# A change to a kernel

A Trainium2 kernel in Tile. Each change is traced through the code before it is run; then its result is given, and at the end why.

## The inputs

From the reference program:

~~~python
kernel_name = 'mk_conv_preact_d2_conv_nhwc32_825e79'
~~~

The reference program's inputs, by name, type and shape:

~~~text
x: float32 [16, 256, 32, 32]
L0_conv_pos_embedding: float32 [1, 1024, 256]
L0_conv_w_qkv: float32 [256, 384]
L0_conv_w_out: float32 [128, 256]
L0_conv_b_out: float32 [256]
L0_conv_w_ff1: float32 [256, 128]
L0_conv_b_ff1: float32 [128]
L0_conv_w_ff2: float32 [128, 256]
L0_conv_b_ff2: float32 [256]
L0_conv_g1: float32 [256]
L0_conv_beta1: float32 [256]
L0_conv_g2: float32 [256]
L0_conv_beta2: float32 [256]
L1_conv_rel_h: float32 [1, 256, 1, 32]
L1_conv_rel_w: float32 [1, 256, 32, 1]
L1_conv_gate_w: float32 [256, 256, 3]
L1_conv_gate_b: float32 [256]
L1_conv_in_proj_w: float32 [1024, 256]
L1_conv_conv_w: float32 [512, 1, 4]
L1_conv_conv_b: float32 [512]
L1_conv_x_proj_w: float32 [144, 512]
L1_conv_dt_proj_w: float32 [512, 16]
L1_conv_dt_proj_b: float32 [512]
L1_conv_A_log: float32 [512, 64]
L1_conv_D: float32 [512]
L1_conv_out_proj_w: float32 [256, 512]
~~~

## The kernel

This version passes the check below.

~~~python
from contextlib import ExitStack
from itertools import chain
import concourse.bass as bass
import concourse.tile as tile
from concourse import mybir
from concourse._compat import with_exitstack
from concourse.bass import ds, ts
from concourse.masks import make_identity
F32 = mybir.dt.float32
AF = mybir.ActivationFunctionType
ALU = mybir.AluOpType
AX = mybir.AxisListType
PSUM = bass.MemoryType.PSUM
DRAM = bass.MemoryType.DRAM
P = 128
C = 256
KC = C // P
L = 1024
HL = 512
NG = 16
HEADS, DH = 4, 32
INNER = HEADS * DH
NJ = L // P
DI = 512
ND = DI // P
NS = 64
RANK = 16
CONV = 4
_COLS = {}
_n = 0
for _name, _w in (
    ("b_out", KC), ("b_ff2", KC), ("g1", KC), ("beta1", KC), ("g2", KC), ("beta2", KC),
    ("b_ff1", 1), ("conv_b", ND), ("dt_b", ND), ("D", ND),
    ("conv_w", ND * CONV), ("rel_h", KC * 32), ("rel_w", KC * 32), ("A_log", ND * NS),
):
    _COLS[_name] = (_n, _w)
    _n += _w
NV = _n
@with_exitstack
def attention_then_scan_kernel(
    ctx: ExitStack,
    tc: tile.TileContext,
    x: bass.AP,
    pos: bass.AP,
    w_qk: bass.AP,
    w_v: bass.AP,
    w_out: bass.AP,
    w_ff1: bass.AP,
    w_ff2: bass.AP,
    w_gate: bass.AP,
    w_in: bass.AP,
    w_x: bass.AP,
    w_dt: bass.AP,
    w_o: bass.AP,
    gate_bias: bass.AP,
    vecs: bass.AP,
    out: bass.AP,
):
    nc = tc.nc
    B = x.shape[0]
    def pool(name, bufs, **kw):
        return ctx.enter_context(tc.tile_pool(name=name, bufs=bufs, **kw))
    const = pool("const", 1)
    xres = pool("xres", 2)
    xpads = pool("xpads", 2)
    wide = pool("wide", 10)
    upool = pool("upool", 2 * ND)
    dtp = pool("dtp", 1)
    dels = pool("dels", 2)
    half = pool("half", 4)
    ptp = pool("ptp", 3)
    small = pool("small", 2)
    scan = pool("scan", 2)
    bcd = pool("bcd", 2, space=DRAM)
    mm = pool("mm", 3, space=PSUM)
    accp = pool("accp", 1, space=PSUM)
    yps = pool("yps", 1, space=PSUM)
    vec = const.tile([P, NV], F32, name="vec")
    nc.sync.dma_start(vec, vecs)
    def col(name, i=0, n=1):
        o, w = _COLS[name]
        assert i + n <= w
        return vec[:, o + i : o + i + n]
    def weight(name, src, k):
        t = const.tile([P, k, src.shape[-1]], F32, name=name)
        nc.sync.dma_start(t, src.rearrange("(k p) e -> p k e", p=P))
        return t
    wqk_s = weight("wqk_s", w_qk, KC)
    wv_s = weight("wv_s", w_v, KC)
    wout_s = weight("wout_s", w_out, 1)
    wff1_s = weight("wff1_s", w_ff1, KC)
    wff2_s = weight("wff2_s", w_ff2, 1)
    win_s = weight("win_s", w_in, KC)
    wx_s = weight("wx_s", w_x, ND)
    wo_s = weight("wo_s", w_o, ND)
    wg_s = const.tile([P, KC, 3, C], F32, name="wg_s")
    nc.sync.dma_start(wg_s, w_gate.rearrange("(k p) t o -> p k t o", p=P))
    wdt_s = const.tile([RANK, DI], F32, name="wdt_s")
    nc.sync.dma_start(wdt_s, w_dt)
    gate_b = const.tile([P, HL], F32, name="gate_b")
    for q in range(2):
        nc.sync.dma_start(gate_b[:, ts(q, C)], gate_bias.partition_broadcast(P))
    ident = const.tile([P, P], F32, name="ident")
    make_identity(nc, ident)
    avg = const.tile([P, P], F32, name="avg")
    nc.vector.memset(avg, 1.0 / C)
    eps = const.tile([P, 1], F32, name="eps")
    nc.vector.memset(eps, 1e-5)
    a_neg = const.tile([P, ND * NS], F32, name="a_neg")
    nc.scalar.activation(a_neg, col("A_log", 0, ND * NS), AF.Exp)
    nc.vector.tensor_scalar(a_neg, a_neg, -1.0, None, ALU.mult)
    def psum(name, dims=P):
        return mm.tile([P, HL], F32, name=name, tag="mm")[:dims]
    def work(name, n=L):
        return wide.tile([P, L + 2 + CONV], F32, name=name, tag="wide")[:, :n]
    def hwork(name):
        return half.tile([P, HL], F32, name=name, tag="half")
    def hs(h):
        return ts(h, HL)
    def grouped(ap):
        return ap.rearrange("p (h g t) -> p h g t", g=NG, t=2)
    def over_group(s):
        return s.unsqueeze(1).unsqueeze(3).to_broadcast([P, L // (2 * NG), NG, 2])
    def group_norm(src, dst):
        def mean_of(parts, name):
            s = small.tile([P, KC, NG], F32, name=f"{name}_s", tag=f"{name}_s")
            for k in range(KC):
                view = parts[k].rearrange("p (h g t) -> p g h t", g=NG, t=2)
                nc.vector.tensor_reduce(s[:, k, :], view, AX.XY, ALU.add)
            m = psum(f"{name}_ps")[:, :NG]
            for k in range(KC):
                nc.tensor.matmul(m, avg, s[:, k, :], start=(k == 0), stop=(k == KC - 1))
            return m
        per = C / (C * L / NG)
        m = mean_of(src, "gn_m")
        mean = small.tile([P, NG], F32, name="gn_mean", tag="gn_mean")
        nc.vector.tensor_scalar(mean, m, per, None, ALU.mult)
        yield
        sq = []
        for k in range(KC):
            nc.vector.tensor_tensor(
                grouped(dst[k]), grouped(src[k]), over_group(mean), ALU.subtract
            )
            q = work("gn_sq")
            nc.scalar.activation(q, dst[k], AF.Square)
            sq.append(q)
            yield
        v = mean_of(sq, "gn_v")
        rstd = small.tile([P, NG], F32, name="gn_rstd", tag="gn_rstd")
        nc.scalar.activation(rstd, v, AF.Ln, bias=eps, scale=per)
        nc.scalar.activation(rstd, rstd, AF.Exp, scale=-0.5)
        yield
        for k in range(KC):
            nc.vector.tensor_tensor(
                grouped(dst[k]), grouped(dst[k]), over_group(rstd), ALU.mult
            )
            yield
    def layer_norm(src, dst, g, b):
        for h in range(2):
            m = psum("ln_m")
            for k in range(KC):
                nc.tensor.matmul(m, avg, src[k][:, hs(h)], start=(k == 0), stop=(k == KC - 1))
            v = psum("ln_v")
            for k in range(KC):
                d = dst[k][:, hs(h)]
                nc.vector.tensor_tensor(d, src[k][:, hs(h)], m, ALU.subtract)
                q = hwork("ln_sq")
                nc.scalar.activation(q, d, AF.Square)
                nc.tensor.matmul(v, avg, q, start=(k == 0), stop=(k == KC - 1))
            r = hwork("ln_r")
            nc.scalar.activation(r, v, AF.Ln, bias=eps)
            nc.scalar.activation(r, r, AF.Exp, scale=-0.5)
            yield
            for k in range(KC):
                d = dst[k][:, hs(h)]
                nc.vector.scalar_tensor_tensor(d, d, col(g, k), r, ALU.mult, ALU.mult)
                nc.vector.tensor_scalar(d, d, col(b, k), None, ALU.add)
            yield
    state = [dict() for _ in range(B)]
    def attention_layer(b):
        X = xres.tile([P, KC, L], F32, name="X", tag="X")
        state[b]["X"] = X
        nc.gpsimd.dma_start(X, x[b].rearrange("(k p) l -> p k l", p=P))
        tok = []
        for k in range(KC):
            t = work("tok")
            nc.gpsimd.dma_start(t, pos[ts(k, P), :])
            tok.append(t)
        yield
        xs = [X[:, k, :] for k in range(KC)]
        gn = [work("gn") for _ in range(KC)]
        yield from group_norm(xs, gn)
        for k in range(KC):
            nc.vector.tensor_tensor(tok[k], tok[k], gn[k], ALU.add)
        yield
        xn = [work("xn") for _ in range(KC)]
        yield from layer_norm(tok, xn, "g1", "beta1")
        vv = []
        for g in range(2):
            t = work("vv").rearrange("p (j h e) -> p j h e", j=NJ // 2, h=HEADS)
            nc.gpsimd.memset(t[:, :, :, DH:], 1.0)
            ps = psum("v_ps").rearrange("p (j e) -> p j e", j=NJ // 2)
            for j in range(NJ // 2):
                for k in range(KC):
                    nc.tensor.matmul(
                        ps[:, j, :], xn[k][:, ts(g * (NJ // 2) + j, P)], wv_s[:, k, :],
                        start=(k == 0), stop=(k == KC - 1),
                    )
            nc.scalar.copy(t[:, :, :, :DH], ps.rearrange("p j (h d) -> p j h d", h=HEADS))
            vv.append(t)
            yield
        def query_key(h):
            qa, ka = work("qa"), work("ka")
            for hf in range(2):
                ps = psum("qk_ps", 2 * DH)
                for k in range(KC):
                    nc.tensor.matmul(
                        ps, wqk_s[:, k, ts(h, 2 * DH)], xn[k][:, hs(hf)],
                        start=(k == 0), stop=(k == KC - 1),
                    )
                nc.scalar.activation(qa[:DH, hs(hf)], ps[:DH], AF.Copy, scale=DH**-0.5)
                nc.scalar.copy(ka[:DH, hs(hf)], ps[DH:])
            nc.gpsimd.memset(ka[DH : DH + 1], 1.0)
            return qa, ka
        ao = sums = None
        for h in range(HEADS):
            qa, ka = query_key(h)
            yield
            mx = small.tile([P, NJ, 2], F32, name="mx", tag="mx")
            for c in range(NJ):
                for hf in range(2):
                    s = psum("s_ps")
                    nc.tensor.matmul(
                        s, qa[:DH, ts(c, P)], ka[:DH, hs(hf)], start=True, stop=True
                    )
                    nc.vector.tensor_reduce(mx[:, c, hf : hf + 1], s, AX.X, ALU.max)
                yield
            neg = small.tile([P, NJ], F32, name="neg", tag="neg")
            nc.vector.tensor_reduce(neg, mx, AX.X, ALU.max, negate=True)
            for hf in range(2):
                row = psum("row_ps", 1)
                for c in range(NJ // 2):
                    i = hf * (NJ // 2) + c
                    nc.tensor.matmul(
                        row[:, ts(c, P)], neg[:, i : i + 1], ident, start=True, stop=True
                    )
                nc.scalar.copy(qa[DH : DH + 1, hs(hf)], row)
            yield
            if h == 0:
                ao, sums = work("ao"), work("sums")
            for hf in range(2):
                av = accp.tile([P, HL], F32, name="av", tag="av")[: 2 * DH]
                for j in range(NJ):
                    s = psum("st_ps")
                    nc.tensor.matmul(
                        s, ka[: DH + 1, ts(j, P)], qa[: DH + 1, hs(hf)], start=True, stop=True
                    )
                    pt = ptp.tile([P, HL], F32, name="pt", tag="pt")
                    nc.scalar.activation(pt, s, AF.Exp)
                    nc.tensor.matmul(
                        av, vv[j // (NJ // 2)][:, j % (NJ // 2), h, :], pt,
                        start=(j == 0), stop=(j == NJ - 1),
                    )
                    if j % 2:
                        yield
                nc.scalar.copy(ao[ts(h, DH), hs(hf)], av[:DH])
                nc.scalar.copy(sums[ts(h, DH), hs(hf)], av[DH:])
            yield
        for hf in range(2):
            nc.vector.reciprocal(sums[:, hs(hf)], sums[:, hs(hf)])
            nc.vector.tensor_tensor(ao[:, hs(hf)], ao[:, hs(hf)], sums[:, hs(hf)], ALU.mult)
            for k in range(KC):
                ps = psum("o_ps")
                nc.tensor.matmul(ps, wout_s[:, 0, ts(k, P)], ao[:, hs(hf)], start=True, stop=True)
                t = tok[k][:, hs(hf)]
                nc.vector.scalar_tensor_tensor(t, ps, col("b_out", k), t, ALU.add, ALU.add)
            yield
        xn = [work("xn2") for _ in range(KC)]
        yield from layer_norm(tok, xn, "g2", "beta2")
        for k in range(KC):
            nc.gpsimd.tensor_tensor(xs[k], xs[k], tok[k], ALU.add)
        hdn = work("hdn")
        for hf in range(2):
            ps = psum("f1_ps")
            for k in range(KC):
                nc.tensor.matmul(
                    ps, wff1_s[:, k, :], xn[k][:, hs(hf)], start=(k == 0), stop=(k == KC - 1)
                )
            nc.scalar.activation(hdn[:, hs(hf)], ps, AF.Gelu, bias=col("b_ff1"))
        for hf in range(2):
            for k in range(KC):
                ps = psum("f2_ps")
                nc.tensor.matmul(ps, wff2_s[:, 0, ts(k, P)], hdn[:, hs(hf)], start=True, stop=True)
                t = xs[k][:, hs(hf)]
                nc.vector.scalar_tensor_tensor(t, ps, col("b_ff2", k), t, ALU.add, ALU.add)
            yield
    def scan_inputs(b):
        X = state[b]["X"]
        xp = xpads.tile([P, KC, L + 2], F32, name="xp", tag="xp")
        state[b]["xp"] = xp
        nc.gpsimd.memset(xp[:, :, 0:1], 0.0)
        nc.gpsimd.memset(xp[:, :, L + 1 : L + 2], 0.0)
        body = [xp[:, k, 1 : L + 1] for k in range(KC)]
        yield from group_norm([X[:, k, :] for k in range(KC)], body)
        for k in range(KC):
            v = body[k].rearrange("p (i j) -> p i j", j=32)
            rh = col("rel_h", 32 * k, 32).unsqueeze(1).to_broadcast([P, 32, 32])
            rw = col("rel_w", 32 * k, 32).unsqueeze(2).to_broadcast([P, 32, 32])
            nc.vector.tensor_tensor(v, v, rh, ALU.add)
            nc.vector.tensor_tensor(v, v, rw, ALU.add)
            yield
        us = []
        for d in range(ND):
            up = work("up", L + CONV - 1)
            nc.gpsimd.memset(up[:, : CONV - 1], 0.0)
            u = upool.tile([P, L], F32, name="u", tag="u")
            last = d * CONV + CONV - 1
            for hf in range(2):
                ps = psum("u_ps")
                for k in range(KC):
                    nc.tensor.matmul(
                        ps, win_s[:, k, ts(d, P)], body[k][:, hs(hf)],
                        start=(k == 0), stop=(k == KC - 1),
                    )
                nc.scalar.copy(up[:, ds(CONV - 1 + hf * HL, HL)], ps)
                nc.scalar.activation(
                    u[:, hs(hf)], ps, AF.Identity,
                    bias=col("conv_b", d), scale=col("conv_w", last),
                )
            yield
            for t in range(CONV - 1):
                nc.vector.scalar_tensor_tensor(
                    u, up[:, t : t + L], col("conv_w", d * CONV + t), u, ALU.mult, ALU.add
                )
            us.append(u)
            yield
        for u in us:
            nc.scalar.activation(u, u, AF.Silu)
        yield
        dt = dtp.tile([RANK, L], F32, name="dt", tag="dt")
        bc = work("bc")
        for hf in range(2):
            for dst, lo, n in ((dt, 0, RANK), (bc, RANK, 2 * NS)):
                ps = psum("x_ps", n)
                for d in range(ND):
                    nc.tensor.matmul(
                        ps, wx_s[:, d, lo : lo + n], us[d][:, hs(hf)],
                        start=(d == 0), stop=(d == ND - 1),
                    )
                nc.scalar.copy(dst[:, hs(hf)], ps)
            yield
        rows = bcd.tile([2 * NS, L], F32, name="rows", tag="rows")
        nc.gpsimd.dma_start(rows, bc)
        state[b].update(us=us, dt=dt, rows=rows)
        yield
    def deltas(b, d):
        delta = dels.tile([P, L], F32, name="delta", tag="delta", bufs=2)
        for hf in range(2):
            ps = psum("d_ps")
            nc.tensor.matmul(
                ps, wdt_s[:, ts(d, P)], state[b]["dt"][:, hs(hf)], start=True, stop=True
            )
            o = delta[:, hs(hf)]
            e, s, l = hwork("sp_e"), hwork("sp_s"), hwork("sp_l")
            nc.scalar.activation(e, ps, AF.Abs, bias=col("dt_b", d))
            nc.scalar.activation(e, e, AF.Exp, scale=-1.0)
            nc.vector.tensor_scalar(s, e, 1.0, None, ALU.add)
            nc.scalar.activation(l, s, AF.Ln)
            nc.vector.scalar_tensor_tensor(e, s, 1.0, e, ALU.subtract, ALU.subtract)
            nc.vector.tensor_tensor(l, l, e, ALU.subtract)
            nc.scalar.activation(o, ps, AF.Relu, bias=col("dt_b", d))
            nc.vector.tensor_tensor(o, o, l, ALU.add)
        du = dels.tile([P, L], F32, name="du", tag="du", bufs=2)
        nc.vector.tensor_tensor(du, delta, state[b]["us"][d], ALU.mult)
        return delta, du
    def scan_layer(b, side):
        us, rows = state[b]["us"], state[b]["rows"]
        for pair in range(ND // 2):
            blocks = (2 * pair, 2 * pair + 1)
            dd = [deltas(b, d) for d in blocks]
            ys = [yps.tile([P, L], F32, name="y", tag=f"y{i}") for i in range(2)]
            for n in range(NS):
                bt = scan.tile([P, L], F32, name="bt", tag="bt")
                ct = scan.tile([P, L], F32, name="ct", tag="ct")
                nc.sync.dma_start(bt, rows[n : n + 1].partition_broadcast(P))
                nc.sync.dma_start(ct, rows[NS + n : NS + n + 1].partition_broadcast(P))
                for i, d in enumerate(blocks):
                    delta, du = dd[i]
                    da = scan.tile([P, L], F32, name="da", tag="da")
                    at = d * NS + n
                    nc.scalar.activation(da, delta, AF.Exp, scale=a_neg[:, at : at + 1])
                    hh = scan.tile([P, L], F32, name="hh", tag="hh")
                    nc.vector.tensor_tensor(hh, du, bt, ALU.mult)
                    nc.vector.tensor_tensor_scan(hh, da, hh, 0.0, ALU.mult, ALU.add)
                    nc.vector.tensor_tensor(hh, hh, ct, ALU.mult)
                    for hf in range(2):
                        nc.tensor.matmul(
                            ys[i][:, hs(hf)], ident, hh[:, hs(hf)],
                            start=(n == 0), stop=(n == NS - 1),
                        )
                next(side, None)
            for i, d in enumerate(blocks):
                for hf in range(2):
                    u = us[d][:, hs(hf)]
                    nc.vector.scalar_tensor_tensor(
                        u, u, col("D", d), ys[i][:, hs(hf)], ALU.mult, ALU.add
                    )
            for d in blocks:
                for hf in range(2):
                    ps = psum("z_ps")
                    for k in range(KC):
                        nc.tensor.matmul(
                            ps, win_s[:, k, ds(DI + d * P, P)],
                            state[b]["xp"][:, k, ds(1 + hf * HL, HL)],
                            start=(k == 0), stop=(k == KC - 1),
                        )
                    z = hwork("z")
                    nc.scalar.activation(z, ps, AF.Silu)
                    u = us[d][:, hs(hf)]
                    nc.vector.tensor_tensor(u, u, z, ALU.mult)
    def gate_and_store(b):
        st = state[b]
        for o in range(KC):
            for hf in range(2):
                ps = psum("g_ps")
                for q in range(2):
                    first = o * HL + hf * 2 + q
                    for i in range(3 * KC):
                        k, t = divmod(i, 3)
                        nc.tensor.matmul(
                            ps[:, ts(q, C)], st["xp"][:, k, ds(first + t, P, 4)], wg_s[:, k, t, :],
                            start=(i == 0), stop=(i == 3 * KC - 1),
                        )
                g = hwork("g")
                nc.vector.tensor_tensor(g, ps, gate_b, ALU.add)
                nc.scalar.activation(g, g, AF.Sigmoid)
                ps = psum("m_ps")
                for q in range(2):
                    first = o * HL + hf * 2 + q
                    for d in range(ND):
                        nc.tensor.matmul(
                            ps[:, ts(q, C)], st["us"][d][:, ds(first, P, 4)], wo_s[:, d, :],
                            start=(d == 0), stop=(d == ND - 1),
                        )
                nc.vector.tensor_tensor(g, g, ps, ALU.mult)
                t = st["X"][:, o, hs(hf)]
                nc.gpsimd.tensor_tensor(t, t, g, ALU.add)
                yield
            nc.gpsimd.dma_start(out[b, ts(o, P), :], st["X"][:, o, :])
        st.clear()
    def prepare(b):
        return chain(attention_layer(b), scan_inputs(b))
    for _ in prepare(0):
        pass
    for b in range(B):
        parts = []
        if b > 0:
            parts.append(gate_and_store(b - 1))
        if b + 1 < B:
            parts.append(prepare(b + 1))
        side = chain(*parts)
        scan_layer(b, side)
        for _ in side:
            pass
    for _ in gate_and_store(B - 1):
        pass
def kernel(**inputs):
    import numpy as np
    import concourse.bacc as bacc
    from concourse.bass_utils import run_bass_kernel_spmd
    a0 = {k[8:]: np.asarray(v) for k, v in inputs.items() if k.startswith("L0_conv_")}
    a1 = {k[8:]: np.asarray(v) for k, v in inputs.items() if k.startswith("L1_conv_")}
    x = np.asarray(inputs["x"])
    B = x.shape[0]
    def by_part(v, k):
        return v.reshape(k, P, -1).transpose(1, 0, 2).reshape(P, -1)
    qkv = a0["w_qkv"].reshape(C, 3, HEADS, DH)
    parts = {
        "b_out": by_part(a0["b_out"], KC), "b_ff2": by_part(a0["b_ff2"], KC),
        "g1": by_part(a0["g1"], KC), "beta1": by_part(a0["beta1"], KC),
        "g2": by_part(a0["g2"], KC), "beta2": by_part(a0["beta2"], KC),
        "b_ff1": by_part(a0["b_ff1"], 1),
        "conv_b": by_part(a1["conv_b"], ND), "dt_b": by_part(a1["dt_proj_b"], ND),
        "D": by_part(a1["D"], ND), "conv_w": by_part(a1["conv_w"], ND),
        "rel_h": by_part(a1["rel_h"], KC), "rel_w": by_part(a1["rel_w"], KC),
        "A_log": by_part(a1["A_log"], ND),
    }
    arrays = {
        "x": x.reshape(B, C, L),
        "pos": a0["pos_embedding"][0].T,
        "w_qk": qkv[:, :2].transpose(0, 2, 1, 3).reshape(C, 2 * INNER),
        "w_v": qkv[:, 2].reshape(C, INNER),
        "w_out": a0["w_out"],
        "w_ff1": a0["w_ff1"],
        "w_ff2": a0["w_ff2"],
        "w_gate": a1["gate_w"].transpose(1, 2, 0),
        "w_in": a1["in_proj_w"].T,
        "w_x": a1["x_proj_w"].T,
        "w_dt": a1["dt_proj_w"].T,
        "w_o": a1["out_proj_w"].T,
        "gate_bias": a1["gate_b"][None],
        "vecs": np.concatenate([parts[n] for n in _COLS], axis=1),
    }
    arrays = {f"in_{k}_dram": np.ascontiguousarray(v) for k, v in arrays.items()}
    nc = bacc.Bacc("TRN2", target_bir_lowering=False, num_devices=1)
    args = [
        nc.dram_tensor(k, v.shape, mybir.dt.from_np(v.dtype), kind="ExternalInput").ap()
        for k, v in arrays.items()
    ]
    args.append(nc.dram_tensor("out_0_dram", (B, C, L), F32, kind="ExternalOutput").ap())
    with tile.TileContext(nc) as tc:
        attention_then_scan_kernel(tc, *args)
    r = run_bass_kernel_spmd(nc, [arrays], core_ids=[0])
    return r.results[0]["out_0_dram"].reshape(x.shape)
~~~

## The check

Each version is built for the chip and then run in the instruction-level simulator with its race detector on. The run must end, and the outputs must be finite and agree with the reference within bounds. A version can fail by a data race, a semaphore race, a deadlock, NaN or inf, wrong values, a read of memory that it has not written, or a refusal by the build. The simulator fills memory that was never written with NaN and refuses most reads of bytes that still belong to an earlier tile. Tile gives a tile its slot at its first write; tiles of one tag take their slots in the order in which the code first writes them, while other ready work may be reordered; a deadlock over slots is found when the kernel is built. The race detector takes semaphore waits and drains, with what follows from them, as order. Queue order serves between TensorE's matmuls and transposes, except in the row-tile case below; on another engine it does not order a compute instruction's write after an earlier compute instruction's read, whatever the distance. It also counts as data races, when nothing orders them, two engines on one PSUM bank and 32-partition quadrant, reads included; two matmuls from different row tiles of one tiling mode into one bank and quadrant; and two Pool instructions in which different Q7 cores both read or both write the same 16 partitions, the cores being counted from each operand's start partition. A wait on an engine's compute instruction covers its earlier compute instructions. Most reads of SBUF or PSUM bytes last written under another tensor's name are refused, padding included.

## Change 1, to the kernel above

~~~diff
--- before.py
+++ after.py
@@ -102,6 +102,13 @@
         nc.sync.dma_start(gate_b[:, ts(q, C)], gate_bias.partition_broadcast(P))
     ident = const.tile([P, P], F32, name="ident")
     make_identity(nc, ident)
+    fold = const.tile([P, 2, P], F32, name="fold")
+    nc.vector.memset(fold, 0.0)
+    for i in range(2):
+        for j in range(2):
+            nc.vector.tensor_copy(
+                fold[ts(j, 64), i, ts(i, 64)], ident[ts(j, 64), ts(j, 64)]
+            )
     avg = const.tile([P, P], F32, name="avg")
     nc.vector.memset(avg, 1.0 / C)
     eps = const.tile([P, 1], F32, name="eps")
@@ -209,62 +216,78 @@
             nc.scalar.copy(t[:, :, :, :DH], ps.rearrange("p j (h d) -> p j h d", h=HEADS))
             vv.append(t)
             yield
-        def query_key(h):
+        def query_key(pair):
             qa, ka = work("qa"), work("ka")
             for hf in range(2):
-                ps = psum("qk_ps", 2 * DH)
+                ps = psum("qk_ps")
                 for k in range(KC):
                     nc.tensor.matmul(
-                        ps, wqk_s[:, k, ts(h, 2 * DH)], xn[k][:, hs(hf)],
+                        ps, wqk_s[:, k, ts(pair, P)], xn[k][:, hs(hf)],
                         start=(k == 0), stop=(k == KC - 1),
                     )
-                nc.scalar.activation(qa[:DH, hs(hf)], ps[:DH], AF.Copy, scale=DH**-0.5)
-                nc.scalar.copy(ka[:DH, hs(hf)], ps[DH:])
-            nc.gpsimd.memset(ka[DH : DH + 1], 1.0)
+                for e in range(2):
+                    o = 2 * DH * e
+                    nc.scalar.activation(
+                        qa[o : o + DH, hs(hf)], ps[o : o + DH], AF.Copy, scale=DH**-0.5
+                    )
+                    nc.scalar.copy(ka[o : o + DH, hs(hf)], ps[o + DH : o + 2 * DH])
+            for e in range(2):
+                nc.gpsimd.memset(ka[2 * DH * e + DH : 2 * DH * e + DH + 1], 1.0)
             return qa, ka
         ao = sums = None
-        for h in range(HEADS):
-            qa, ka = query_key(h)
-            yield
-            mx = small.tile([P, NJ, 2], F32, name="mx", tag="mx")
+        for pair in range(HEADS // 2):
+            qa, ka = query_key(pair)
+            yield
+            mx = small.tile([P, 2, NJ, 2], F32, name="mx", tag="mx")
             for c in range(NJ):
                 for hf in range(2):
-                    s = psum("s_ps")
-                    nc.tensor.matmul(
-                        s, qa[:DH, ts(c, P)], ka[:DH, hs(hf)], start=True, stop=True
-                    )
-                    nc.vector.tensor_reduce(mx[:, c, hf : hf + 1], s, AX.X, ALU.max)
-                yield
-            neg = small.tile([P, NJ], F32, name="neg", tag="neg")
+                    for e in range(2):
+                        r = ds(2 * DH * e, DH)
+                        s = psum("s_ps")
+                        nc.tensor.matmul(
+                            s, qa[r, ts(c, P)], ka[r, hs(hf)], start=True, stop=True
+                        )
+                        nc.vector.tensor_reduce(mx[:, e, c, hf : hf + 1], s, AX.X, ALU.max)
+                    yield
+            neg = small.tile([P, 2, NJ], F32, name="neg", tag="neg")
             nc.vector.tensor_reduce(neg, mx, AX.X, ALU.max, negate=True)
-            for hf in range(2):
-                row = psum("row_ps", 1)
-                for c in range(NJ // 2):
-                    i = hf * (NJ // 2) + c
-                    nc.tensor.matmul(
-                        row[:, ts(c, P)], neg[:, i : i + 1], ident, start=True, stop=True
-                    )
-                nc.scalar.copy(qa[DH : DH + 1, hs(hf)], row)
-            yield
-            if h == 0:
+            for e in range(2):
+                o = 2 * DH * e + DH
+                for hf in range(2):
+                    row = psum("row_ps", 1)
+                    for c in range(NJ // 2):
+                        i = hf * (NJ // 2) + c
+                        nc.tensor.matmul(
+                            row[:, ts(c, P)], neg[:, e, i : i + 1], ident, start=True, stop=True
+                        )
+                    nc.scalar.copy(qa[o : o + 1, hs(hf)], row)
+            yield
+            if pair == 0:
                 ao, sums = work("ao"), work("sums")
             for hf in range(2):
-                av = accp.tile([P, HL], F32, name="av", tag="av")[: 2 * DH]
+                av = accp.tile([P, HL], F32, name="av", tag="av")
                 for j in range(NJ):
-                    s = psum("st_ps")
-                    nc.tensor.matmul(
-                        s, ka[: DH + 1, ts(j, P)], qa[: DH + 1, hs(hf)], start=True, stop=True
-                    )
-                    pt = ptp.tile([P, HL], F32, name="pt", tag="pt")
-                    nc.scalar.activation(pt, s, AF.Exp)
-                    nc.tensor.matmul(
-                        av, vv[j // (NJ // 2)][:, j % (NJ // 2), h, :], pt,
-                        start=(j == 0), stop=(j == NJ - 1),
-                    )
-                    if j % 2:
-                        yield
-                nc.scalar.copy(ao[ts(h, DH), hs(hf)], av[:DH])
-                nc.scalar.copy(sums[ts(h, DH), hs(hf)], av[DH:])
+                    pts = []
+                    for e in range(2):
+                        r = ds(2 * DH * e, DH + 1)
+                        s = psum("st_ps")
+                        nc.tensor.matmul(
+                            s, ka[r, ts(j, P)], qa[r, hs(hf)], start=True, stop=True
+                        )
+                        pt = ptp.tile([P, HL], F32, name="pt", tag="pt")
+                        nc.scalar.activation(pt, s, AF.Exp)
+                        pts.append(pt)
+                    for e in range(2):
+                        nc.tensor.matmul(
+                            av[ts(e, 2 * DH)],
+                            vv[j // (NJ // 2)][:, j % (NJ // 2), 2 * pair + e, :], pts[e],
+                            start=(j == 0), stop=(j == NJ - 1),
+                        )
+                    yield
+                for e in range(2):
+                    h, o = 2 * pair + e, 2 * DH * e
+                    nc.scalar.copy(ao[ts(h, DH), hs(hf)], av[o : o + DH])
+                    nc.scalar.copy(sums[ts(h, DH), hs(hf)], av[o + DH : o + 2 * DH])
             yield
         for hf in range(2):
             nc.vector.reciprocal(sums[:, hs(hf)], sums[:, hs(hf)])
@@ -354,7 +377,7 @@
         state[b].update(us=us, dt=dt, rows=rows)
         yield
     def deltas(b, d):
-        delta = dels.tile([P, L], F32, name="delta", tag="delta", bufs=2)
+        delta = dels.tile([P, L], F32, name="delta", tag="delta", bufs=1)
         for hf in range(2):
             ps = psum("d_ps")
             nc.tensor.matmul(
@@ -370,54 +393,60 @@
             nc.vector.tensor_tensor(l, l, e, ALU.subtract)
             nc.scalar.activation(o, ps, AF.Relu, bias=col("dt_b", d))
             nc.vector.tensor_tensor(o, o, l, ALU.add)
-        du = dels.tile([P, L], F32, name="du", tag="du", bufs=2)
+        du = dels.tile([P, L], F32, name="du", tag="du", bufs=1)
         nc.vector.tensor_tensor(du, delta, state[b]["us"][d], ALU.mult)
         return delta, du
     def scan_layer(b, side):
         us, rows = state[b]["us"], state[b]["rows"]
-        for pair in range(ND // 2):
-            blocks = (2 * pair, 2 * pair + 1)
-            dd = [deltas(b, d) for d in blocks]
-            ys = [yps.tile([P, L], F32, name="y", tag=f"y{i}") for i in range(2)]
+        for d in range(ND):
+            delta, du = deltas(b, d)
+            y4 = [yps.tile([P, 2, HL], F32, name="y", tag=f"y{i}") for i in range(2)]
+            hhs = []
             for n in range(NS):
                 bt = scan.tile([P, L], F32, name="bt", tag="bt")
                 ct = scan.tile([P, L], F32, name="ct", tag="ct")
                 nc.sync.dma_start(bt, rows[n : n + 1].partition_broadcast(P))
                 nc.sync.dma_start(ct, rows[NS + n : NS + n + 1].partition_broadcast(P))
-                for i, d in enumerate(blocks):
-                    delta, du = dd[i]
-                    da = scan.tile([P, L], F32, name="da", tag="da")
-                    at = d * NS + n
-                    nc.scalar.activation(da, delta, AF.Exp, scale=a_neg[:, at : at + 1])
-                    hh = scan.tile([P, L], F32, name="hh", tag="hh")
-                    nc.vector.tensor_tensor(hh, du, bt, ALU.mult)
-                    nc.vector.tensor_tensor_scan(hh, da, hh, 0.0, ALU.mult, ALU.add)
-                    nc.vector.tensor_tensor(hh, hh, ct, ALU.mult)
-                    for hf in range(2):
-                        nc.tensor.matmul(
-                            ys[i][:, hs(hf)], ident, hh[:, hs(hf)],
-                            start=(n == 0), stop=(n == NS - 1),
-                        )
+                da = scan.tile([P, L], F32, name="da", tag="da")
+                at = d * NS + n
+                nc.scalar.activation(da, delta, AF.Exp, scale=a_neg[:, at : at + 1])
+                hh = scan.tile([P, L], F32, name="hh", tag="hh", bufs=4)
+                nc.vector.tensor_tensor(hh, du, bt, ALU.mult)
+                nc.vector.tensor_tensor_scan(hh, da, hh, 0.0, ALU.mult, ALU.add)
+                nc.vector.tensor_tensor(hh, hh, ct, ALU.mult)
+                hhs.append(hh)
+                if n % 2 == 0:
+                    continue
+                for hf in range(2):
+                    for j in range(2):
+                        for i in range(2):
+                            nc.tensor.matmul(
+                                y4[i][ts(j, 64), hf, :], ident[ts(i, 64), ts(i, 64)],
+                                hhs[j][ts(i, 64), hs(hf)],
+                                start=(n == 1), stop=(n == NS - 1),
+                            )
+                hhs = []
                 next(side, None)
-            for i, d in enumerate(blocks):
-                for hf in range(2):
-                    u = us[d][:, hs(hf)]
-                    nc.vector.scalar_tensor_tensor(
-                        u, u, col("D", d), ys[i][:, hs(hf)], ALU.mult, ALU.add
+            for hf in range(2):
+                y = psum("y_ps")
+                for i in range(2):
+                    t = hwork("yq")
+                    nc.scalar.copy(t, y4[i][:, hf, :])
+                    nc.tensor.matmul(y, fold[:, i, :], t, start=(i == 0), stop=(i == 1))
+                u = us[d][:, hs(hf)]
+                nc.vector.scalar_tensor_tensor(u, u, col("D", d), y, ALU.mult, ALU.add)
+            for hf in range(2):
+                ps = psum("z_ps")
+                for k in range(KC):
+                    nc.tensor.matmul(
+                        ps, win_s[:, k, ds(DI + d * P, P)],
+                        state[b]["xp"][:, k, ds(1 + hf * HL, HL)],
+                        start=(k == 0), stop=(k == KC - 1),
                     )
-            for d in blocks:
-                for hf in range(2):
-                    ps = psum("z_ps")
-                    for k in range(KC):
-                        nc.tensor.matmul(
-                            ps, win_s[:, k, ds(DI + d * P, P)],
-                            state[b]["xp"][:, k, ds(1 + hf * HL, HL)],
-                            start=(k == 0), stop=(k == KC - 1),
-                        )
-                    z = hwork("z")
-                    nc.scalar.activation(z, ps, AF.Silu)
-                    u = us[d][:, hs(hf)]
-                    nc.vector.tensor_tensor(u, u, z, ALU.mult)
+                z = hwork("z")
+                nc.scalar.activation(z, ps, AF.Silu)
+                u = us[d][:, hs(hf)]
+                nc.vector.tensor_tensor(u, u, z, ALU.mult)
     def gate_and_store(b):
         st = state[b]
         for o in range(KC):
~~~

### Trace

1. The diff, in order.
 - New const tile `fold` [128,2,128]: a memset and four 64x64 copies from `ident`.
 - `query_key(pair)`: full-height `qk_ps`; `qa`/`ka` hold head e at partitions 64e..64e+32.
 - `mx` [P,2,NJ,2] and `neg` [P,2,NJ]; scores with K=32 at partition 0 or 64.
 - Row of negated maxima written at partition 32 or 96.
 - `st_ps` with K=33 at 0 or 64; `av` halves written by M=64 matmuls; more yields.
 - `delta` and `du` go to bufs=1; `hh` goes to bufs=4.
 - `scan_layer` handles one d at a time; `y4[i]` [P,2,HL] takes 64x64 tiles; then `y_ps` is folded through `yq`.

2. `fold`. The memset writes all bytes, and the copy sets fold[64j+p, i, 64i+p]=1. `ident` is written by `make_identity` earlier. The diagonal block `ident[ts(j,64), ts(j,64)]` is a 64x64 identity for j=0 and j=1. Both operands start at partition 64j.

3. SBUF space, since the passing total may be close to the limit of about 208 KiB. Const: vec has 425 columns, padded to 1728; wqk 2048; wv, wout, wff1, wff2 4096; win 8192; wx 2304; wo 4096; wg 6144; wdt 2048; gate_b 2048; ident and avg 1024; eps 32; a_neg 1024. That is 34784. The pools: xres 16384, xpads 16448, wide 41280, upool 32768, dtp 4096, dels 16384, half 8192, ptp 6144, small 960, scan 32768. Total before: 210208. Changes: fold +1024, small +192, dels -8192, scan +8192. Total after: 211424, which leaves about 1,400 bytes. PSUM: mm 3 banks, av 1, y0 and y1 two banks each, so 8 as before.

4. Projection layout. `w_qk` columns are head*64 with q then k. For pair=1, ts(1,128) gives heads 2 and 3. ps[0:32] is q of the first, ps[32:64] its k, ps[64:96] and ps[96:128] the second. The copies to `ka[o : o + DH]` start at 0 and 64, from 32 and 96. Are bytes 33..63 of `qa` ever read? Scores read ds(64e,32), and the exponent pass reads ds(64e,33). Rows 32 and 96 come from the Pool memset (`ka`) and `nc.scalar.copy(qa[o : o + 1, ...], row)`. Nothing unwritten is read.

5. Row tiles in the scores. e=0 uses rows from 0 and e=1 rows from 64. The Trainium skill's PSUM page says different row tiles in one bank collide. Could both land in one `mm` bank? Each takes its own `psum("s_ps")`, and a slot comes back only after its DVE reduce or ACT Exp, which itself waited on the matmul. Two live tiles have separate banks, and a reused one is ordered through the reader. The 33-row operand at 64 fits inside rows 64..127.

6. Maxima. `mx[:, e, c, hf : hf + 1]` covers 2x8x2 columns; the X reduce gives [P,2,8]. For e=1, hf=1, c=3, i=7. The row is 512 wide and lands at partition 96. Values match the old per-head ones.

7. `av`. K=128 with outputs at partitions 0..63 and 64..127 uses one row tile and two column tiles. Would start=True for e=1 at j=0 clear e=0's bits? That page says clearing reaches only the quadrants written; e=0 owns quadrants 0-1 and e=1 owns 2-3. Both pts are live at once, against ptp bufs=3. The final copies take av[o:o+32] to ao[32h] and av[o+32:o+64] to sums[32h].

8. `wide` slots. tok 2, xn 2, vv 2, qa, ka, ao, sums = 10. Pair 1's qa and ka need pair 0's released, whose last readers come earlier in the code. The `if pair == 0` allocation precedes the copies. No circular wait.

9. The y accumulation. n=0: the hh is stored, then `continue`. n=1: hhs has two; j=0 takes even n and j=1 odd n; start at n=1. n=33 adds. n=63 has stop. Row tile i writes only `y4[i]`, whose two banks belong to one row tile. j picks quadrants 0-1 or 2-3, so each start clears its own half, per hf bank. hh: two held, four slots, and both are released by the matmuls before more are needed.

10. Fold arithmetic. y[64i+p] = t_i[p] + t_i[64+p], where t_i's halves are even-n and odd-n sums of rows 64i+p. This is the full sum. Both fold matmuls are K=128 into one fresh `y_ps`. The DVE operation then has one PSUM input, `y`. `yq` takes two of four half slots, freed by the matmuls.

11. Single `delta` and `du`. deltas(b,1) is called after d=0's 64 trips, so the last readers of delta(b,0) come earlier in code order. `us[d]` is updated only after `du` for that d; us[d+1] is still untouched.

12. The side generator against `dtp` bufs=1. Side steps per d are 32, and deltas(b,3) reads dt(b) after 96 steps instead of 64. Does dt(b+1) get written before that? Attention yields: 1, group norm 6, add 1, layer norm 4, vv 2 = 14. Each pair gives 1+16+1+16+1=35, so 84; out 2, layer norm 4, ff 2 gives 92. scan_inputs: group norm 6 (98), rel 2 (100), us 8 (108), silu 1 (109). The first dt write is in step 110, or 114 with the four gate yields. That is after 96, so the old dt is finished in code order.

13. Half slots at the d boundaries. Layer norm holds `r` across yields 9, 11, 87, 89, or 13, 15, 91, 93 with the gate. Boundaries are 32, 64, 96, 128; none is held. No yield leaves an `mm` tile open either, and `av` lives in its own pool. upool holds 4+4 u tiles, and gate_and_store(b-1) frees its four first.

14. Weighing. No lasting fault was found. The riskiest new access is the 64x64 tiled accumulation. It is closed by `y4[i][ts(j, 64), hf, :]` being indexed with the same i as the row tile, which keeps the row tiles in separate banks. The remaining doubt is the space margin of about 1,400 bytes. The forecast is a pass.

Verdict before the run: it passes the check (chance of passing: 88 in 100).

### Result

The version passed the check. It also gave the right result on a Trainium2 chip.

## Why change 1 passed

A near version deadlocked:

~~~text
DeadlockException: Deadlock detected!
Tile X_6087 (needed by I-6088, InstDMACopy from kernel.py::190) is waiting for a slot of tag 'X' (without tag= or offset=, a tile's tag is its name) of pool 'xres' (bufs=2); all of that tag's slots are held by X_1131, X_142.
Tile xp_9630 (needed by I-9631, InstMemset from kernel.py::324) is waiting for a slot of tag 'xp' (without tag= or offset=, a tile's tag is its name) of pool 'xpads' (bufs=2); all of that tag's slots are held by xp_4619, xp_944.
[cut]
~~~

From that version to this one:

~~~diff
--- before.py
+++ after.py
@@ -64,5 +64,5 @@
     xres = pool("xres", 2)
     xpads = pool("xpads", 2)
-    wide = pool("wide", 9)
+    wide = pool("wide", 10)
     upool = pool("upool", 2 * ND)
     dtp = pool("dtp", 1)
@@ -428,15 +428,10 @@
                 hhs = []
                 next(side, None)
-            parts = []
-            for i in range(2):
-                t = work("yq").rearrange("p (h t) -> p h t", h=2)
-                nc.scalar.copy(t, y4[i])
-                parts.append(t)
             for hf in range(2):
                 y = psum("y_ps")
                 for i in range(2):
-                    nc.tensor.matmul(
-                        y, fold[:, i, :], parts[i][:, hf, :], start=(i == 0), stop=(i == 1)
-                    )
+                    t = hwork("yq")
+                    nc.scalar.copy(t, y4[i][:, hf, :])
+                    nc.tensor.matmul(y, fold[:, i, :], t, start=(i == 0), stop=(i == 1))
                 u = us[d][:, hs(hf)]
                 nc.vector.scalar_tensor_tensor(u, u, col("D", d), y, ALU.mult, ALU.add)
~~~

The easiest break is slots. `scan_layer` folds y while the side generator is paused. Before d=1 of b=0 it stands at yield 32, with `tok`, `xn`, `vv`, `qa` and `ka` holding eight `wide` slots. At yield 64, inside pair 1, `xn` has had its last read and `ao` and `sums` make eight again. The tiles held at each of these pauses are read again only by code that comes later. At yields 32 and 64 two of the ten `wide` slots are free. `t = hwork("yq")` takes `half` slots instead. No generator holds one at yields 32, 64, 96 or 128, and each `yq` is freed by its own matmul.

The near version used `work("yq")`, two `wide` slots: ten wanted at yield 32 against nine, and ten again at yield 64. Its `wide` of 9 is also one short of attention's own ten, so the first `sums` already has no slot. The `wide` of 9 is enough by this count, and `work("yq")` alone is not; each alone was not run.

The printed message names only `X_6087` and `xp_9630`, third-batch tiles that wait behind held ones. That fits either cause; the part that would name a `wide` tile is cut. The rule, from the code and Tile's slot order: the live tiles of a tag across a paused generator plus the new ones must fit its `bufs`, unless a held tile's last reader can run without the new ones.

The trace in hindsight. The forecast was right. Steps 8 and 13 decided it: ten live `wide` tiles against ten slots, and no `half` slot held at yields 32, 64, 96 or 128. Recounted, the yields are 14 before the pairs, 35 a pair, 92 for attention, and 110 or 114 for the first `dt` write. The space sum of 211424 bytes also holds, leaving about 1,400. The result settles the doubt over space and, for the checker, the 64x64 accumulation; the chip run gave right values too. No step rested on a left-out line.

To carry over. When a scratch tile is added to a loop that advances a paused generator, count the slots of its tag held at each pause and add the new ones. Check also that the generator's own peak fits `bufs`.
